# A change to a kernel

A Trainium2 kernel in raw Bass. Each change is traced through the code before it is run; then its result is given, and at the end why.

## The inputs

From the reference program:

~~~python
kernel_name = 'mk_gnn_preln_d2_gnn_r8_077df8'
~~~

The reference program's inputs, by name, type and shape:

~~~text
x: float32 [6250, 256]
src: int32 [206250]
dst: int32 [206250]
edge_attr_10: float32 [206250, 10]
edge_attr_4: float32 [206250, 4]
edge_weight: float32 [206250]
L0_gnn_w1: float32 [256, 256]
L0_gnn_gamma1: float32 [256]
L0_gnn_beta1: float32 [256]
L0_gnn_w2: float32 [256, 256]
L0_gnn_eps_weight: float32 [1]
L0_gnn_gamma_h: float32 [256]
L0_gnn_beta_h: float32 [256]
L1_gnn_w_00_0: float32 [64, 64]
L1_gnn_w_11_0: float32 [64, 64]
L1_gnn_w_01_1: float32 [64, 64]
L1_gnn_w_10_1: float32 [64, 64]
L1_gnn_fc_w1: float32 [10, 64]
L1_gnn_fc_w2: float32 [64, 1]
~~~

## The kernel

This version passes the check below. Parts that the changes do not touch are left out, as marked.

~~~python
import concourse.bass as bass
from concourse import mybir
from concourse.alu_op_type import AluOpType as ALU
from contextlib import ExitStack
N, E, D, MUL = 6250, 206250, 256, 64
P = 128
J = 4
# ... lines 8 to 13 stand in the diff
NPAD = PAIRS * 2 * P
FAR = 8192
CH = 400
NCH = NPAD // CH
LAST = N - (NCH - 1) * CH
TILE_ROOM = 6 * 2 * D
EMB, HID = 10, 64
KROUND = 256
# ... lines 22 to 24 left out
DST_TILES = -(-SB // P)
f32, i32, bf16 = mybir.dt.float32, mybir.dt.int32, mybir.dt.bfloat16
ACT = mybir.ActivationFunctionType
AX = mybir.AxisListType
FEATURES = [MUL + 3 * i for i in range(MUL)] + list(range(MUL)) + [MUL + 3 * i + v for v in (1, 2) for i in range(MUL)]
# ... lines 30 to 33 left out
class Memory:
    def __init__(self, nc, ctx):
        def sb(name, shape, dt=f32):
            return ctx.enter_context(nc.sbuf_tensor(name, shape, dt))
# ... lines 38 to 43 left out
        at = [3 * NPAD]
# ... lines 45 to 48 left out
        self.w_edge = part((SB + 1) * J)
        self.attr = part(SB * J * 4).rearrange("p (t j c) -> p t j c", j=J, c=4)
        self.w1T = part(2 * D).rearrange("p (k o) -> p k o", k=2)
        self.w2T = part(2 * D).rearrange("p (k o) -> p k o", k=2)
        self.emb = part(SLOTS * P).rearrange("p (u e) -> p u e", u=SLOTS)
        self.hid = part(2 * 2 * P).rearrange("p (b q e) -> p b q e", b=2, q=2)
        self.fc1 = part(4 * HID)
# ... lines 56 to 58 left out
        self.rows = sb("rows", [P, SLOTS, J, D])
        self.idx = sb("idx", [P, SLOTS, J], i32)
# ... lines 61 to 64 left out
        self.rel = sb("rel", [P, SB + 1, J])
        self.coef = sb("coef", [P, SB + 1, J, 4])
        self.sel = sb("sel", [P, 2, J, 4, W])
        self.stage = self.coef[:, 0:2 * 5 * 2 * P // (4 * J), :, :].rearrange("p (b x) j c -> p b (x j c)", b=2)\
# ... lines 69 to 74 left out
        self.dst_f, self.dst_z = tiles[:, 0], tiles[:, 1]
# ... lines 76 to 83 left out
        self.rounds_i = sb("rounds_i", [1, 1], i32)
        self.iota0 = sb("iota0", [P, W])
        self.iota = sb("iota", [P, W])
        self.wk = sb("wk", [P, 5, D])
        self.fc2 = sb("fc2", [P, 2])
# ... lines 89 to 91 left out
        self.bn_par = sb("bn_par", [P, 4, 2])
        self.eps_w = sb("eps_w", [P, 1])
# ... lines 94 to 110 left out
        self.ps = [ctx.enter_context(nc.psum_tensor(f"bank{i}", [P, 512], f32)) for i in range(8)]
# ... lines 112 to 117 left out
def sems(nc, ctx, *names):
    return [ctx.enter_context(nc.semaphore(n)) for n in names]
def pair_rows(table, i):
    return table[bass.ds(i * (2 * P), 2 * P), :].rearrange("(a p) f -> p a f", p=P)
def at(i, *steps):
    return isinstance(i, int) and i in steps
def node_pairs(eng, step, peeled=2, unroll=2):
    assert PAIRS % unroll == 1 and peeled % unroll == 0
    for i in range(peeled):
        step(i, i % unroll, i // unroll, i < 2)
    with eng.Fori(peeled // unroll, PAIRS // unroll) as s:
        for b in range(unroll):
            step(unroll * s + b, b, s, False)
    step(PAIRS - 1, 0, PAIRS // unroll, False)
def variance(nc, m, dve, chain, var_ready, mark, i, b, src):
    nc.vector.bn_stats(m.st6[:, b, 0, :], src[:, 0, :])
    nc.vector.bn_stats(m.st6[:, b, 1, :], src[:, 1, :]).then_inc(chain, 1)
    dve.wait_ge(chain, 2 * i + 1)
    dve.sem_inc(mark, 1)
    nc.vector.bn_aggr(m.tmv[:, b, 0, :], m.st6[:, b, 0, :])
    nc.vector.bn_aggr(m.tmv[:, b, 1, :], m.st6[:, b, 1, :]).then_inc(var_ready, 1)
def norm_factors(nc, m, dve, chain, std_ready, ready, i, b, factors_read):
    if factors_read is not None:
        dve.wait_ge(factors_read, i - 1)
    dve.wait_ge(std_ready, i + 1)
    nc.vector.reciprocal(m.rstd[:, b, :], m.std[:, b, :]).then_inc(chain, 1)
    dve.wait_ge(chain, 2 * i + 2)
    nc.vector.scalar_tensor_tensor(m.nmr[:, b, :], m.tmv[:, b, :, 0], -1.0, m.rstd[:, b, :],
                                   ALU.mult, ALU.mult).then_inc(ready, 1)
# ... lines 147 to 163 stand in the diff
        hT_bank = [m.ps[b] for b in range(2)]
        g_bank = [m.ps[2 + b] for b in range(2)]
        gT_bank = [m.ps[4 + b] for b in range(2)]
        spans, bases = m.ps[6], m.ps[7]
        x_t, h_t, xh_t, g_t = m.x_in, m.tile_a[:, 2:4], m.tile_b[:, 0:2], m.tile_b[:, 2:4]
        half = PAIRS // 2
        alpha = (2.0 * MUL) ** -0.5
        @block.sync
        def _(sp):
            def store_g(i, b):
                sp.wait_ge(g_sb, i + 1)
                sp.sem_inc(mark_s, 1)
                sp.dma_start(pair_rows(m.g_tab, i), g_t[:, b]).then_inc(g_out[b], 16)
            def store_xh(i, b):
# ... lines 178 to 192 stand in the diff
                store_g(i, i % 2)
            for sem in (xh_out, g_out):
                sp.wait_ge(sem[0], 16 * (half + 1))
                sp.wait_ge(sem[1], 16 * half)
        @block.vector
        def _(dve):
            steps = [0]
            def link(ins):
                steps[0] += 1
                ins.then_inc(tail, 1)
                dve.wait_ge(tail, steps[0])
# ... lines 204 to 208 left out
            def step(i, u, s, first):
                b = u % 2
                dve.wait_ge(x_in[u], 16 * s + 16)
                variance(nc, m, dve, chain, var_ready, mark_d, i, b, x_t[u])
                norm_factors(nc, m, dve, chain, std_ready, factors, i, b, None if first else h_ready)
                if not at(i, 0):
                    hT_out(i - 1, 1 - b, first or at(i, 2))
                aside(i)
            def aside(i):
                for k in range(DST_TILES):
                    if at(i, k + 1):
                        dve.wait_ge(dst_in[k], 16)
                        link(nc.vector.tensor_copy(m.dst_f[:, k, :], m.dst_f[:, k, :].bitcast(i32)))
                    if at(i, k + 2):
                        link(nc.vector.scalar_tensor_tensor(m.dst_z[:, k, :], m.dst_f[:, k, :], float(FAR),
                                                            m.dst_f[:, k, :], ALU.is_lt, ALU.mult))
                        nc.vector.tensor_reduce(m.colmin[:, k:k + 1], m.dst_f[:, k, :], AX.X, ALU.min)
                    if at(i, k + 3):
                        link(nc.vector.tensor_reduce(m.colspan[:, k:k + 1], m.dst_z[:, k, :], AX.X, ALU.max))
                if at(i, DST_TILES + 3):
                    dve.wait_ge(constants, 3)
                    link(nc.vector.tensor_tensor(m.colspan[:, :], m.colspan[:, :], m.colmin[:, :], ALU.subtract))
                    for k in range(DST_TILES):
                        for diag, col in ((m.diag_span, m.colspan), (m.diag_min, m.colmin)):
                            last = nc.vector.tensor_scalar(diag[:, P * k:P * (k + 1)], m.ident[:, :], col[:, k:k + 1],
                                                           None, ALU.mult)
                    last.then_inc(col_ready, 1)
                if at(i, DST_TILES + 4):
                    dve.wait_ge(small_in, 16 * 5)
                    nc.vector.tensor_scalar_mul(m.fc2[:, :], m.fc2[:, :], SILU_NORM / HID ** 0.5 / NEIGHBOURS ** 0.5)
                    link(nc.vector.tensor_scalar_mul(m.wk[:, :, :], m.wk[:, :, :], alpha))
                    for k, part, column, name in WK_BLOCKS:
                        if name == "w_11_0":
                            block_of_k = m.wk[MUL * part:MUL * (part + 1), k, MUL * column:MUL * (column + 1)]
                            nc.vector.tensor_scalar_mul(block_of_k, block_of_k, 3.0 ** -0.5)
                if at(i, DST_TILES + 5):
                    dve.wait_ge(spread, 1)
                    dve.wait_ge(constants, 5)
                    link(nc.vector.tensor_scalar_min(m.base_bc[:, :], bases[:, 0:DST_TILES * P], float(NPAD - W)))
                    link(nc.vector.tensor_reduce(m.spanmax[:, :], spans[:, 0:DST_TILES * P], AX.X, ALU.max))
                if at(i, DST_TILES + 6):
# ... lines 250 to 256 stand in the diff
                    link(nc.vector.tensor_tensor(m.rel[:, 0:SB, :], m.rel[:, 0:SB, :],
                                                 m.base_bc[:, 0:SB].unsqueeze(2).to_broadcast([P, SB, J]), ALU.subtract))
                    nc.vector.tensor_scalar_add(m.rel[:, SB, :], m.rel[:, 0, :], -float(W))
            node_pairs(dve, step, peeled=12, unroll=4)
# ... lines 261 to 278 stand in the diff
                    act.wait_ge(gT_ready, i - 1)
                    act.wait_ge(g_out[b], 16 * stored)
                nc.scalar.activation(g_t[:, b], g_bank[b][:, :].rearrange("p (a f) -> p a f", a=2), ACT.Copy).then_inc(g_sb, 1)
            def first_addend(i, b):
                act.wait_ge(gT_ready, i + 1)
                act.sem_inc(mark_a, 1)
                nc.scalar.activation(m.agg3[:, 0:2, bass.ds(i * (2 * P), 2 * P)],
                                     gT_bank[b][:, :].rearrange("p (k n) -> p k n", k=2), ACT.Copy,
                                     scale=m.eps_w[:, 0:1]).then_inc(addend, 1)
            def step(i, u, s, first):
                b = u % 2
                root(nc, m, act, var_ready, std_ready, i, b)
                act.wait_ge(factors, i + 1)
                if not first:
                    act.wait_ge(hT_ready, i - 1)
                    act.wait_ge(xh_ready, i - 1)
                for a in range(2):
                    last = nc.scalar.activation(h_t[:, b, a, :], x_t[u][:, a, :], ACT.Relu,
                                                bias=m.nmr[:, b, a:a + 1], scale=m.rstd[:, b, a:a + 1])
                last.then_inc(h_ready, 1)
                if not first:
                    g_evac(i - 2, b, 2 * s + u // 2 - 1, at(i, 2, 3))
                if not (first or at(i, 2)):
                    first_addend(i - 3, 1 - b)
            act.wait_ge(constants, 2)
            act.wait_ge(early_in, 32)
# ... lines 305 to 311 left out
        def _(pe):
            def transpose_h(i, b, first):
# ... lines 314 to 316 left out
                pe.sem_inc(mark_pe, 1)
                for a in range(2):
                    for k in range(2):
                        last = nc.tensor.transpose(hT_bank[b][:, 2 * P * k + P * a:2 * P * k + P * (a + 1)],
                                                   h_t[:, b, a, P * k:P * (k + 1)], m.ident[:, :])
                last.then_inc(hT_ready, 1)
            def multiply(i, b, first):
# ... lines 324 to 326 left out
                pe.sem_inc(mark_pe, 1)
                for a in range(2):
                    for k in range(2):
                        last = nc.tensor.matmul(g_bank[b][:, D * a:D * (a + 1)],
                                                m.hT[:, b, 2 * P * k + P * a:2 * P * k + P * (a + 1)],
                                                m.w1T[:, k, :], start=(k == 0), stop=(k == 1))
                last.then_inc(g_ready, 1)
            def transpose_g(i, b, first):
# ... lines 335 to 337 left out
                pe.sem_inc(mark_pe, 1)
                for a in range(2):
                    for k in range(2):
                        last = nc.tensor.transpose(gT_bank[b][:, 2 * P * k + P * a:2 * P * k + P * (a + 1)],
                                                   g_t[:, b, a, P * k:P * (k + 1)], m.ident[:, :])
                last.then_inc(gT_ready, 1)
            def step(i, u, s, first):
                b = u % 2
                transpose_h(i, b, first)
                if not at(i, 0):
                    multiply(i - 1, 1 - b, first or at(i, 2))
                if not first:
                    transpose_g(i - 2, b, at(i, 2, 3))
                if at(i, DST_TILES + 3):
                    pe.wait_ge(col_ready, 1)
                    nc.tensor.matmul(spans[:, 0:DST_TILES * P], m.ones[:, :], m.diag_span, start=True, stop=True)
                    nc.tensor.matmul(bases[:, 0:DST_TILES * P], m.ones[:, :], m.diag_min, start=True, stop=True).then_inc(spread, 1)
            pe.wait_ge(constants, 4)
            pe.wait_ge(early_in, 32)
            node_pairs(pe, step, peeled=8, unroll=4)
# ... lines 358 to 361 left out
        def _(pool):
            nc.gpsimd.memset(m.dst_f[:, DST_TILES - 1, :], 0.0).then_inc(constants, 1)
            nc.gpsimd.memset(m.eps_bn[:, :], EPS).then_inc(constants, 1)
            nc.gpsimd.memset(m.ident[:, :], 0.0).then_inc(made, 1)
            pool.wait_ge(made, 1)
            nc.gpsimd.affine_select(out=m.ident[:, :], in_=m.ident[:, :], compare_op=ALU.not_equal, fill=1.0,
                                    base=0, pattern=[[-1, P]], channel_multiplier=1).then_inc(constants, 1)
            nc.gpsimd.memset(m.ones[:, :], 1.0).then_inc(constants, 1)
            nc.gpsimd.iota(m.iota0[:, :], pattern=[[1, W]], base=0, channel_multiplier=0,
                           allow_small_or_imprecise_dtypes=True)
            nc.gpsimd.iota(m.thresh[:, :], pattern=[[W, KROUND]], base=W, channel_multiplier=0,
                           allow_small_or_imprecise_dtypes=True).then_inc(constants, 1)
            def step(i, u, s, first):
                b = u % 2
                pool.wait_ge(h_ready, i + 1)
                if not first:
                    pool.wait_ge(xh_out[b], 16 * (2 * s + u // 2))
                pool.sem_inc(mark_p, 1)
                nc.gpsimd.tensor_tensor(xh_t[:, b], x_t[u], h_t[:, b], ALU.add).then_inc(xh_ready, 1)
# ... lines 381 to 392 stand in the diff
    ctx = ExitStack()
    with ctx:
        names = ("idx_landed", "emb_landed", "rows_landed")
        idx_landed, emb_landed, rows_landed = (sems(nc, ctx, *(f"{tag}{n}{u}" for u in range(SLOTS))) for n in names)
        (sel_ready, sums_ready, sums_sb, sumsT_ready, added, hid_ready, hid_sb, rad_ready, rad_sb, chain, mask_ready,
         mark_d, mark_pe, mark_p, mark_s) = sems(nc, ctx, *(tag + n for n in (
             "sel_ready", "sums_ready", "sums_sb", "sumsT_ready", "added", "hid_ready", "hid_sb", "rad_ready",
             "rad_sb", "chain", "mask_ready", "mark_d", "mark_pe", "mark_p", "mark_s")))
        block = ctx.enter_context(nc.Block())
        width = W if first else 4 * W
        sums = [m.ps[b][0:width, 0:D] for b in range(2)]
        sumsT = [m.ps[2 + b][:, 0:3 * W] for b in range(2)]
        hidden = [m.ps[4 + b][:, 0:2 * P] for b in range(2)]
# ... lines 406 to 435 stand in the diff
                    pe.wait_ge(hid_sb, g + SLOTS - 1)
                    pe.sem_inc(mark_pe, 1)
                    for q in range(2):
# ... lines 439 to 445 stand in the diff
                for j in range(J):
                    sel = m.sel0[:, b, j, :] if first else m.sel[:, b, j, :, :].rearrange("p c n -> p (c n)")
                    last = nc.tensor.matmul(sums[b], sel, m.rows[:, u, j, :], start=(j == 0), stop=(j == J - 1))
                last.then_inc(sums_ready, 1)
                if first:
                    pe.wait_ge(hid_sb, g + SLOTS + 1)
                    pe.wait_ge(rad_sb, g + 1)
                    pe.sem_inc(mark_pe, 1)
                    for q in range(2):
                        last = nc.tensor.matmul(radial[b][:, 2 * q:2 * q + 2], m.hid[:, b, q, :], m.fc2[:, :],
                                                start=True, stop=True)
                    last.then_inc(rad_ready, 1)
                pe.wait_ge(added, g + 1)
                pe.sem_inc(mark_pe, 1)
                if first:
                    for j in range(J):
                        nc.tensor.matmul(sumsT[b][:, 2 * W:3 * W], m.ones_b[:, :], m.maskb[:, b, j, :],
                                         start=(j == 0), stop=(j == J - 1))
                pe.wait_ge(sums_sb, g + SLOTS + 1)
                pe.sem_inc(mark_pe, 1)
                if first:
                    for k in range(2):
                        last = nc.tensor.transpose(sumsT[b][:, W * k:W * (k + 1)], sums_out[b][:, P * k:P * (k + 1)],
                                                   m.ident[0:W, 0:W])
                else:
                    for q, (_, (col, _)) in enumerate(PARTS[:4]):
# ... lines 472 to 484 stand in the diff
                    nc.scalar.activation(m.hid[:, b, :, :], hidden[b].rearrange("p (q e) -> p q e", q=2), ACT.Silu,
                                         scale=EMB ** -0.5).then_inc(hid_sb, 1)
                act.wait_ge(sums_ready, g + 1)
                if not first:
                    nc.scalar.activation(sums_out[b][:, D:D + MUL], sums[b][:, MUL:2 * MUL], ACT.Copy)
                nc.scalar.activation(sums_out[b][:, 0:D], sums[b], ACT.Copy).then_inc(sums_sb, 1)
            superblocks(nc, act, m, step)
        @block.vector
        def _(dve):
            dve.sem_inc(added, 2)
            dve.sem_inc(rad_sb, 2)
            def select(t, b, step, masks):
                mask = m.maskb[:, b] if first else m.maskf[:, b]
                rel = m.rel[:, bass.ds(t, 1), :].rearrange("p t j -> p (t j)")
                nc.vector.tensor_tensor(mask, m.iota[:, :].unsqueeze(1).to_broadcast([P, J, W]),
                                        rel.unsqueeze(2).to_broadcast([P, J, W]), ALU.is_equal).then_inc(mask_ready, 1)
                dve.wait_ge(mask_ready, masks + 1)
                if first:
                    w = m.w_edge[:, bass.ds(t * J, J)]
                    nc.vector.tensor_tensor(m.sel0[:, b], mask, w.unsqueeze(2).to_broadcast([P, J, W]),
                                            ALU.mult).then_inc(sel_ready, 1)
                else:
                    c = m.coef[:, bass.ds(t, 1), :, :].rearrange("p t j c -> p (t j) c")
                    nc.vector.tensor_tensor(m.sel[:, b], mask.unsqueeze(2).to_broadcast([P, J, 4, W]),
                                            c.unsqueeze(3).to_broadcast([P, J, 4, W]), ALU.mult).then_inc(sel_ready, 1)
# ... lines 510 to 513 left out
            nc.vector.tensor_copy(m.base_i[:, :], m.base_bc[0:1, 0:SB]).then_inc(chain, 1)
            dve.wait_ge(chain, 1)
            select(0, 0, 0, 0)
            rounds = dve.value_load(m.rounds_i[0:1, 0:1], min_val=1, max_val=KROUND)
            with dve.Fori(0, rounds) as r:
                with dve.Fori(0, STEPS) as i:
                    for u in range(SLOTS):
# ... lines 521 to 523 left out
                        if first:
                            dve.wait_ge(rad_ready, g + 1)
                            dve.sem_inc(mark_d, 1)
                            nc.vector.tensor_tensor(m.coef[:, bass.ds(t, 1), :, :].rearrange("p t j c -> p (t j) c"),
                                                    m.attr[:, bass.ds(t, 1), :, :].rearrange("p t j c -> p (t j) c"),
                                                    radial[b].unsqueeze(2).to_broadcast([P, J, 4]), ALU.mult).then_inc(rad_sb, 1)
# ... lines 530 to 539 left out
                dve.wait_ge(sel_ready, (r + 1) * SB + 1)
                nc.vector.tensor_scalar_add(m.iota[:, :], m.iota[:, :], float(W))
                nc.vector.tensor_scalar(m.base_f[:, :], m.base_f[:, :], float(W), float(NPAD - W),
                                        ALU.add, ALU.min).then_inc(chain, 1)
                dve.wait_ge(chain, 2 * r + 2)
                nc.vector.tensor_copy(m.base_i[:, :], m.base_f[:, :]).then_inc(chain, 1)
                dve.wait_ge(chain, 2 * r + 3)
def batch_factors(nc, m, dve, chain, at0, var_ready, std_ready, gamma, beta):
    for k in range(2):
        last = nc.vector.bn_aggr(m.mv[:, k, :], m.stats[:, k, :, :].rearrange("p c s -> p (c s)"))
    last.then_inc(var_ready, 1)
    dve.wait_ge(std_ready, 1)
    nc.vector.reciprocal(m.scale[:, :], m.tmp2[:, :]).then_inc(chain, 1)
    dve.wait_ge(chain, at0 + 1)
    nc.vector.tensor_tensor(m.scale[:, :], m.scale[:, :], m.bn_par[:, gamma, :], ALU.mult).then_inc(chain, 1)
    dve.wait_ge(chain, at0 + 2)
    nc.vector.tensor_tensor(m.tmp2[:, :], m.mv[:, :, 0], m.scale[:, :], ALU.mult).then_inc(chain, 1)
    dve.wait_ge(chain, at0 + 3)
    return nc.vector.tensor_tensor(m.shift[:, :], m.bn_par[:, beta, :], m.tmp2[:, :], ALU.subtract)
def second_product(nc, m):
    ctx = ExitStack()
    with ctx:
        (relu_ready, mm_ready, out_sb, stats_done, chain, deg_moved, norm_early, norm_late, deg_floor, deg_root, deg_ready, scale_ready, var1, std1,
         var2, std2, mark_d, mark_pe) = sems(nc, ctx, *("p_" + n for n in (
# ... lines 564 to 578 left out
        def _(sp):
# ... lines 580 to 585 left out
            sp.dma_start(m.deg[:, 0:early], m.norm_row[:, 0:early].to_broadcast([P, early])).then_inc(norm_early, 16)
            sp.dma_start(m.deg[:, early:NPAD], m.norm_row[:, early:NPAD].to_broadcast([P, NPAD - early])).then_inc(norm_late, 16)
# ... lines 588 to 592 left out
        def _(pe):
            def step(c, b, first, real):
                pe.wait_ge(relu_ready, c + 1)
                if not first:
                    pe.wait_ge(out_sb, c - 1)
                pe.sem_inc(mark_pe, 1)
                for k in range(2):
                    for q in range(2):
                        last = nc.tensor.matmul(banks[b][k], m.w2T[:, q, P * k:P * (k + 1)],
                                                m.agg3[:, q, bass.ds(c * CH, CH)], start=(q == 0), stop=(q == 1))
                last.then_inc(mm_ready, 1)
            chunks(pe, step)
        @block.scalar
        def _(act):
# ... lines 607 to 611 left out
            def step(c, b, first, real):
                for k in range(2):
                    chunk = m.agg3[:, k, bass.ds(c * CH, CH)]
                    last = nc.scalar.activation(chunk, chunk, ACT.Relu, bias=m.shift[:, k:k + 1], scale=m.scale[:, k:k + 1])
                last.then_inc(relu_ready, 1)
# ... lines 617 to 620 left out
        def _(dve):
            def statistics(c, real):
                for k in range(2):
                    last = nc.vector.bn_stats(m.stats[:, k, bass.ds(c, 1), :].rearrange("p c s -> p (c s)"),
# ... lines 625 to 634 left out
            batch_factors(nc, m, dve, chain, 0, var1, std1, 0, 1).then_inc(scale_ready, 1)
            def step(c, b, first, real):
                if at(c, 0):
                    dve.wait_ge(norm_early, 16)
                if at(c, 1):
                    dve.wait_ge(norm_late, 16)
                dve.wait_ge(mm_ready, c + 1)
                for k in range(2):
                    last = nc.vector.tensor_tensor(m.agg3[:, k, bass.ds(c * CH, CH)], banks[b][k],
                                                   m.deg[:, bass.ds(c * CH, CH)], ALU.mult)
                last.then_inc(out_sb, 1)
                if not at(c, 0):
                    dve.wait_ge(out_sb, c)
                    dve.sem_inc(mark_d, 1)
                    statistics(c - 1, CH)
# ... lines 650 to 654 left out
def between(nc, m):
    ctx = ExitStack()
    with ctx:
        xh_in, x2_out, h2_out = (sems(nc, ctx, *(f"b_{n}{u}" for u in range(4))) for n in ("xh_in", "x2_out", "h2_out"))
        (relu_ready, turned, x2_ready, var_ready, std_ready, factors, h2_ready, chain, mark_pe, mark_a, mark_d, mark_s) = sems(nc, ctx, *("b_" + n for n in (
# ... lines 660 to 664 left out
        def _(sp):
            def store_x2(i, u):
                sp.wait_ge(x2_ready, i + 1)
                sp.sem_inc(mark_s, 1)
                sp.dma_start(pair_rows(m.x2_tab, i), x2[:, u]).then_inc(x2_out[u], 16)
            def store_h2(i, u):
                sp.wait_ge(h2_ready, i + 1)
                sp.sem_inc(mark_s, 1)
                sp.dma_start(pair_rows(m.h2_tab, i), h2[:, u]).then_inc(h2_out[u], 16)
            def step(i, u, s, first):
                if not at(i, *early):
                    sp.wait_ge(x2_ready, i - 3)
                sp.dma_start(xh[:, u], pair_rows(m.xh_tab, i)).then_inc(xh_in[u], 16)
                if not first:
                    store_x2(i - 2, (u - 2) % 4)
                if not at(i, *early):
                    store_h2(i - 4, u)
# ... lines 682 to 690 left out
        def _(act):
            def norm(i, u, stored):
                act.wait_ge(factors, i + 1)
                if stored is not None:
                    act.wait_ge(h2_out[u], 16 * stored)
                    act.sem_inc(mark_a, 1)
                for a in range(2):
                    last = nc.scalar.activation(h2[:, u, a, :], x2[:, u, a, :], ACT.Relu,
                                                bias=m.nmr[:, u % 2, a:a + 1], scale=m.rstd[:, u % 2, a:a + 1])
                last.then_inc(h2_ready, 1)
            def step(i, u, s, first):
                if not first:
                    act.wait_ge(turned, i - 1)
                    act.sem_inc(mark_a, 1)
                for k in range(2):
                    last = nc.scalar.activation(relu[:, u % 2, k, :], m.agg3[:, k, bass.ds(i * (2 * P), 2 * P)], ACT.Relu,
                                                bias=m.shift[:, k:k + 1], scale=m.scale[:, k:k + 1])
                last.then_inc(relu_ready, 1)
                if not first:
                    norm(i - 2, (u - 2) % 4, None if at(i, 2, 3, 4, 5) else s - (u < 2))
                if not at(i, 0):
                    root(nc, m, act, var_ready, std_ready, i - 1, 1 - u % 2)
# ... lines 713 to 717 left out
        def _(pe):
            def step(i, b, s, first):
                pe.wait_ge(relu_ready, i + 1)
                if not first:
                    pe.wait_ge(x2_ready, i - 1)
                pe.sem_inc(mark_pe, 1)
                for a in range(2):
                    for k in range(2):
                        last = nc.tensor.transpose(m.ps[b][:, D * a + P * k:D * a + P * (k + 1)],
                                                   relu[:, b, k, P * a:P * (a + 1)], m.ident[:, :])
                last.then_inc(turned, 1)
            node_pairs(pe, step)
        @block.vector
        def _(dve):
# ... lines 732 to 734 left out
            def step(i, u, s, first):
                b = u % 2
                if not at(i, *early):
                    dve.wait_ge(h2_ready, i - 3)
                    dve.wait_ge(x2_out[u], 16 * s)
                dve.wait_ge(xh_in[u], 16 * s + 16)
                dve.wait_ge(turned, i + 1)
                nc.vector.tensor_tensor(x2[:, u], m.ps[b][:, :].rearrange("p (a f) -> p a f", a=2), xh[:, u],
                                        ALU.add).then_inc(x2_ready, 1)
                if not at(i, 0):
                    factors_of(i - 1, 1 - b, at(i, 1, 2))
                dve.wait_ge(x2_ready, i + 1)
                dve.sem_inc(mark_d, 1)
                variance(nc, m, dve, chain, var_ready, mark_d, i, b, x2[:, u])
            node_pairs(dve, step, peeled=4, unroll=4)
# ... lines 750 to 758 left out
def output(nc, m, out):
    ctx = ExitStack()
    with ctx:
        x2_in = sems(nc, ctx, "o_x2_in0", "o_x2_in1")
        out_s = sems(nc, ctx, "o_out0", "o_out1")
        staged, mm_ready, y_ready, mark_a, mark_pe, mark_p = sems(
# ... lines 765 to 770 stand in the diff
                if not first:
                    sp.wait_ge(y_ready, i - 1)
                sp.dma_start(m.tile_a[:, b], pair_rows(m.x2_tab, i)).then_inc(x2_in[b], 16)
            node_pairs(sp, step)
        @block.scalar
        def _(act):
            def step(i, b, s, first):
                if not first:
                    act.wait_ge(mm_ready, i - 1)
                    act.sem_inc(mark_a, 1)
                nc.scalar.activation(stage[:, b], m.acc[:, :, bass.ds(i * (2 * P), 2 * P)], ACT.Copy).then_inc(staged, 1)
            node_pairs(act, step)
        @block.tensor
        def _(pe):
            def step(i, b, s, first):
                pe.wait_ge(staged, i + 1)
                if not first:
# ... lines 788 to 796 stand in the diff
        def _(dve):
            def step(i, b, s, first):
                dve.wait_ge(x2_in[b], 16 * s + 16)
                dve.wait_ge(mm_ready, i + 1)
                if not first:
                    dve.wait_ge(out_s[b], 16 * s)
                nc.vector.tensor_tensor(m.tile_b[:, b], m.tile_a[:, b], m.ps[b][:, :].rearrange("p (a f) -> p a f", a=2),
                                        ALU.add).then_inc(y_ready, 1)
            node_pairs(dve, step)
        @block.gpsimd
        def _(pool):
            half = PAIRS // 2
            rest = N - (PAIRS - 1) * 2 * P
            def step(i, b, s, first):
                pool.wait_ge(y_ready, i + 1)
                pool.sem_inc(mark_p, 1)
                if isinstance(i, int) and i == PAIRS - 1:
                    assert rest <= P
                    pool.dma_start(out[i * 2 * P:N, :], m.tile_b[0:rest, b, 0, :]).then_inc(out_s[b], 16)
                else:
                    pool.dma_start(pair_rows(out, i), m.tile_b[:, b]).then_inc(out_s[b], 16)
            node_pairs(pool, step)
            pool.wait_ge(out_s[0], 16 * (half + 1))
            pool.wait_ge(out_s[1], 16 * half)
def build(nc, x, idx_rows, dst_rows, emb_rows, out, **w):
# ... lines 822 to 828 stand in the diff
        sweep(nc, m, 2, m.h2_tab, idx_rows, emb_rows)
        output(nc, m, out)
def kernel(x, src, dst, edge_attr_10, edge_attr_4, edge_weight, L0_gnn_w1, L0_gnn_gamma1, L0_gnn_beta1, L0_gnn_w2,
           L0_gnn_eps_weight, L0_gnn_gamma_h, L0_gnn_beta_h, L1_gnn_w_00_0, L1_gnn_w_11_0, L1_gnn_w_01_1,
           L1_gnn_w_10_1, L1_gnn_fc_w1, L1_gnn_fc_w2):
    import numpy as np
    import concourse.bacc as bacc
    from concourse.bass_utils import run_bass_kernel_spmd
    def superblocked(a, fill=0):
        a = np.asarray(a).reshape(E, -1)
        a = np.pad(a, ((0, SB * SB_EDGES - E), (0, 0)), constant_values=fill)
        return a.reshape(SB, P, J, -1)
    def by_partition(a, again=True):
        if again:
            a = np.concatenate([a, a[:1]], axis=0)
        return np.swapaxes(a, 0, 1).reshape(P, -1)
    def halves(v):
        v = np.asarray(v)
        return np.swapaxes(v.reshape(2, P, -1), 0, 1)
    dst4 = superblocked(dst, FAR)
    fc1 = np.zeros((J * EMB, J * HID), np.float32)
    for j in range(J):
        fc1[EMB * j:EMB * (j + 1), HID * j:HID * (j + 1)] = L1_gnn_fc_w1
    fc2 = np.zeros((P, 2), np.float32)
    for j in range(2):
        fc2[HID * j:HID * (j + 1), j:j + 1] = L1_gnn_fc_w2
    weights = {"w_00_0": L1_gnn_w_00_0, "w_11_0": L1_gnn_w_11_0, "w_01_1": L1_gnn_w_01_1, "w_10_1": L1_gnn_w_10_1}
    wk = np.zeros((P, 5, D), np.float32)
    for k, part, column, name in WK_BLOCKS:
# ... lines 858 to 864 stand in the diff
        "edge_attr_4": by_partition(superblocked(edge_attr_4), again=False),
        "edge_weight": by_partition(superblocked(edge_weight)),
        "w1T": halves(np.asarray(L0_gnn_w1).T[FEATURES, :]),
        "w2T": halves(np.asarray(L0_gnn_w2).T[:, FEATURES]),
        "bn_par": np.stack([halves(v)[..., 0] for v in (
            L0_gnn_gamma1, L0_gnn_beta1, np.asarray(L0_gnn_gamma_h)[FEATURES], np.asarray(L0_gnn_beta_h)[FEATURES])], axis=1),
        "eps": np.asarray(L0_gnn_eps_weight).reshape(1, 1),
        "fc1": fc1, "fc2": fc2, "wk": wk,
# ... lines 873 to 875 left out
    for name, a in arrays.items():
        a = np.ascontiguousarray(a)
        given[f"in_{name}"] = a
        args[name] = nc.dram_tensor(f"in_{name}", a.shape, mybir.dt.from_np(a.dtype), kind="ExternalInput").ap()
    out = nc.dram_tensor("out_y", (N, D), f32, kind="ExternalOutput").ap()
    build(nc, out=out, **args)
    r = run_bass_kernel_spmd(nc, [given], core_ids=[0])
    return np.ascontiguousarray(r.results[0]["out_y"][:, np.argsort(FEATURES)])
~~~

## The check

Each version is built for the chip and then run in the instruction-level simulator with its race detector on. The run must end, and the outputs must be finite and agree with the reference within bounds. A version can fail by a data race, a semaphore race, a deadlock, NaN or inf, wrong values, a read of memory that it has not written, or a refusal by the build. The simulator fills memory that was never written with NaN and refuses most reads of bytes that still belong to an earlier tile. The race detector takes semaphore waits and drains, with what follows from them, as order. Queue order serves between TensorE's matmuls and transposes, except in the row-tile case below; on another engine it does not order a compute instruction's write after an earlier compute instruction's read, whatever the distance. It also counts as data races, when nothing orders them, two engines on one PSUM bank and 32-partition quadrant, reads included; two matmuls from different row tiles of one tiling mode into one bank and quadrant; and two Pool instructions in which different Q7 cores both read or both write the same 16 partitions, the cores being counted from each operand's start partition. A wait on an engine's compute instruction covers its earlier compute instructions. Most reads of SBUF or PSUM bytes last written under another tensor's name are refused, padding included.

## Change 1, to the kernel above

~~~diff
--- before.py
+++ after.py
@@ -8,6 +8,7 @@
 SB_EDGES = P * J
 SLOTS = 4
 SB = -(-(-(-E // SB_EDGES)) // SLOTS) * SLOTS
+REAL_SB = -(-E // SB_EDGES)
 STEPS = SB // SLOTS
 W = 32
 PAIRS = -(-N // (2 * P))
@@ -147,17 +148,17 @@
 def root(nc, m, act, var_ready, std_ready, i, b):
     act.wait_ge(var_ready, i + 1)
     nc.scalar.activation(m.std[:, b, :], m.tmv[:, b, :, 1], ACT.Sqrt, bias=m.eps_bn[:, 0:1]).then_inc(std_ready, 1)
-def prepare(nc, m, w, x, dst_rows):
+def prepare(nc, m, w, x, idx_rows, dst_rows):
     ctx = ExitStack()
     with ctx:
         x_in = sems(nc, ctx, *(f"n_x_in{b}" for b in range(4)))
         dst_in = sems(nc, ctx, *(f"n_dst_in{k}" for k in range(DST_TILES)))
         g_out = sems(nc, ctx, "n_g_out0", "n_g_out1")
         xh_out = sems(nc, ctx, "n_xh_out0", "n_xh_out1")
-        (constants, small_in, early_in, table_in, made, col_ready, spread, chain, tail, var_ready, std_ready,
+        (constants, small_in, early_in, rel_in, table_in, made, col_ready, spread, chain, tail, var_ready, std_ready,
          factors, h_ready, xh_ready, hT_ready, hT_sb, g_ready, g_sb, gT_ready, addend, mark_a, mark_d, mark_pe,
          mark_p, mark_s) = sems(nc, ctx, *("n_" + n for n in (
-             "constants", "small_in", "early_in", "table_in", "made", "col_ready", "spread",
+             "constants", "small_in", "early_in", "rel_in", "table_in", "made", "col_ready", "spread",
              "chain", "tail", "var_ready", "std_ready", "factors", "h_ready", "xh_ready", "hT_ready", "hT_sb",
              "g_ready", "g_sb", "gT_ready", "addend", "mark_a", "mark_d", "mark_pe", "mark_p", "mark_s")))
         block = ctx.enter_context(nc.Block())
@@ -178,15 +179,40 @@
                 sp.wait_ge(xh_ready, i + 1)
                 sp.sem_inc(mark_s, 1)
                 sp.dma_start(pair_rows(m.xh_tab, i), xh_t[:, b]).then_inc(xh_out[b], 16)
+            def tables(i):
+                if at(i, 0):
+                    sp.dma_start(m.w1T, w["w1T"]).then_inc(early_in, 16)
+                    sp.dma_start(m.eps_w[:, :], w["eps"].to_broadcast([P, 1])).then_inc(early_in, 16)
+                if at(i, 3):
+                    sp.wait_ge(constants, 1)
+                    for k in range(DST_TILES):
+                        rows = min(P, SB - P * k)
+                        sp.dma_start(m.dst_f[0:rows, k, :].bitcast(i32), dst_rows[P * k:P * k + rows, :]).then_inc(dst_in[k], 16)
+                if at(i, 4):
+                    sp.dma_start(m.rel[:, :, :].rearrange("p t j -> p (t j)").bitcast(i32), w["dst_slots"]).then_inc(rel_in, 16)
+                if at(i, 5):
+                    for to, name in ((m.w2T, "w2T"), (m.bn_par[:, :, :], "bn_par"), (m.wk[:, :, :], "wk"),
+                                     (m.fc1[0:J * EMB, :], "fc1"), (m.fc2[:, :], "fc2")):
+                        sp.dma_start(to, w[name]).then_inc(small_in, 16)
+                if at(i, 6):
+                    sp.dma_start(m.w_edge, w["edge_weight"]).then_inc(table_in, 16)
+                    sp.dma_start(m.idx[:, :, :], idx_rows[0:SLOTS, :, :].rearrange("t p j -> p t j")).then_inc(table_in, 16)
+                for k in range(4):
+                    if at(i, 8 + k):
+                        n = SB // 4
+                        sp.dma_start(m.attr[:, n * k:n * (k + 1)].rearrange("p t j c -> p (t j c)"),
+                                     w["edge_attr_4"][:, n * k * 4 * J:n * (k + 1) * 4 * J]).then_inc(table_in, 16)
             def step(i, u, s, first):
                 if not at(i, 0, 1, 2, 3):
                     sp.wait_ge(xh_ready, i - 3)
                 sp.dma_start(x_t[u], pair_rows(x, i)).then_inc(x_in[u], 16)
+                tables(i)
                 if not first:
                     store_xh(i - 2, u % 2)
                 if not at(i, 0, 1, 2, 3):
                     store_g(i - 4, u % 2)
-            node_pairs(sp, step, peeled=4, unroll=4)
+            node_pairs(sp, step, peeled=12, unroll=4)
+            sp.wait_ge(table_in, 16 * 6)
             for i in range(PAIRS - 4, PAIRS):
                 if i >= PAIRS - 2:
                     store_xh(i, i % 2)
@@ -250,7 +276,7 @@
                     link(nc.vector.tensor_scalar(m.thresh[:, :], m.thresh[:, :], m.spanmax[:, 0:1], None, ALU.is_le))
                     link(nc.vector.tensor_reduce(m.rounds_f[:, :], m.thresh[:, :], AX.X, ALU.add))
                     nc.vector.tensor_scalar_add(m.rounds_i[0:1, :], m.rounds_f[0:1, :], 1.0)
-                    dve.wait_ge(table_in, 48)
+                    dve.wait_ge(rel_in, 16)
                     rel = m.rel[:, :, :].rearrange("p t j -> p (t j)")
                     link(nc.vector.tensor_copy(rel, rel.bitcast(i32)))
                 if at(i, DST_TILES + 7):
@@ -261,18 +287,6 @@
             hT_out(PAIRS - 1, 0, False)
         @block.scalar
         def _(act):
-            act.dma_start(m.w1T, w["w1T"]).then_inc(early_in, 16)
-            act.dma_start(m.eps_w[:, :], w["eps"].to_broadcast([P, 1])).then_inc(early_in, 16)
-            act.wait_ge(constants, 1)
-            for k in range(DST_TILES):
-                rows = min(P, SB - P * k)
-                act.dma_start(m.dst_f[0:rows, k, :].bitcast(i32), dst_rows[P * k:P * k + rows, :]).then_inc(dst_in[k], 16)
-            act.dma_start(m.rel[:, :, :].rearrange("p t j -> p (t j)").bitcast(i32), w["dst_slots"]).then_inc(table_in, 16)
-            act.dma_start(m.w_edge, w["edge_weight"]).then_inc(table_in, 16)
-            act.dma_start(m.attr.rearrange("p t j c -> p (t j c)"), w["edge_attr_4"]).then_inc(table_in, 16)
-            for to, name in ((m.w2T, "w2T"), (m.bn_par[:, :, :], "bn_par"), (m.wk[:, :, :], "wk"),
-                             (m.fc1[0:J * EMB, :], "fc1"), (m.fc2[:, :], "fc2")):
-                act.dma_start(to, w[name]).then_inc(small_in, 16)
             def g_evac(i, b, stored, first):
                 act.wait_ge(g_ready, i + 1)
                 if not first:
@@ -381,12 +395,18 @@
             node_pairs(pool, step, peeled=4, unroll=4)
             nc.gpsimd.memset(m.ones_b[:, :], 1.0)
             nc.gpsimd.memset(m.deg, 0.0)
-def superblocks(nc, eng, m, body):
+def superblocks(nc, eng, m, body, peel_last=False):
     rounds = eng.value_load(m.rounds_i[0:1, 0:1], min_val=1, max_val=KROUND)
     with eng.Fori(0, rounds) as r:
-        with eng.Fori(0, STEPS) as i:
+        def step(i, u):
+            unfilled = REAL_SB <= SB - SLOTS + u
+            body(r * SB + i * SLOTS + u, i * SLOTS + u, u, r * STEPS + i, r * (STEPS - unfilled) + i)
+        with eng.Fori(0, STEPS - peel_last) as i:
             for u in range(SLOTS):
-                body(r * SB + i * SLOTS + u, i * SLOTS + u, u, r * STEPS + i)
+                step(i, u)
+        if peel_last:
+            for u in range(SLOTS):
+                step(STEPS - 1, u)
 def sweep(nc, m, layer, table, idx_rows, emb_rows):
     first = layer == 1
     tag = f"e{layer}_"
@@ -406,30 +426,39 @@
         radial = [m.ps[6 + b][:, 0:J] for b in range(2)]
         sums_out = [(m.agg_sb0 if first else m.agg_sb)[0:width, b, :] for b in range(2)]
         accs = m.agg3 if first else m.acc
+        padding = range(REAL_SB, SB)
         @block.sync
         def _(sp):
-            def step(g, t, u, n):
-                sp.wait_ge(sums_sb, g + 1)
-                sp.sem_inc(mark_s, 1)
-                sp.dma_start(m.idx[:, u, :], idx_rows[bass.ds(t, 1), :, :].rearrange("t p j -> p (t j)")).then_inc(idx_landed[u], 16)
+            for u in range(SLOTS):
+                sp.sem_inc(idx_landed[u], 16)
+            def step(g, t, u, n, f):
                 if first:
                     sp.wait_ge(hid_sb, g + 1)
                     sp.sem_inc(mark_s, 1)
                     sp.dma_start(m.emb[0:J * EMB, u, :], emb_rows[bass.ds(t, 1), :, :].rearrange("t k e -> k (t e)")).then_inc(emb_landed[u], 16)
+                sp.wait_ge(sums_sb, g + 1 + SLOTS)
+                sp.sem_inc(mark_s, 1)
+                sp.dma_start(m.idx[:, u, :], idx_rows[bass.ds(t + SLOTS, 1), :, :].rearrange("t p j -> p (t j)")).then_inc(idx_landed[u], 16)
             superblocks(nc, sp, m, step)
+            rounds = sp.value_load(m.rounds_i[0:1, 0:1], min_val=1, max_val=KROUND)
+            for u in range(SLOTS):
+                sp.wait_ge(idx_landed[u], rounds * (16 * STEPS) + 16)
+                sp.sem_inc(mark_s, 1)
         @block.gpsimd
         def _(pool):
-            def step(g, t, u, n):
+            def step(g, t, u, n, f):
+                if at(t, *padding):
+                    return
                 pool.wait_ge(idx_landed[u], 16 * n + 16)
                 pool.sem_inc(mark_p, 1)
                 for j in range(J):
                     pool.indirect_dma_start(out=m.rows[:, u, j, :], out_offset=None, in_=table,
                                             in_offset=bass.IndirectOffsetOnAxis(ap=m.idx[:, u, j:j + 1], axis=0),
                                             bounds_check=N - 1, oob_is_err=False).then_inc(rows_landed[u], 16)
-            superblocks(nc, pool, m, step)
+            superblocks(nc, pool, m, step, peel_last=True)
         @block.tensor
         def _(pe):
-            def step(g, t, u, n):
+            def step(g, t, u, n, f):
                 b = u % 2
                 if first:
                     pe.wait_ge(emb_landed[u], 16 * n + 16)
@@ -439,7 +468,8 @@
                         last = nc.tensor.matmul(hidden[b][:, P * q:P * (q + 1)], m.fc1[0:J * EMB, P * q:P * (q + 1)],
                                                 m.emb[0:J * EMB, u, :], start=True, stop=True)
                     last.then_inc(hid_ready, 1)
-                pe.wait_ge(rows_landed[u], 16 * J * (n + 1))
+                if not at(t, *padding):
+                    pe.wait_ge(rows_landed[u], 16 * J * (f + 1))
                 pe.wait_ge(sel_ready, g + 1)
                 pe.wait_ge(sums_sb, g + SLOTS - 1)
                 pe.sem_inc(mark_pe, 1)
@@ -472,13 +502,13 @@
                         last = nc.tensor.transpose(m.ps[2 + b][:, P * q:P * (q + 1)],
                                                    sums_out[b][:, MUL * col:MUL * (col + 2)], m.ident[:, :])
                 last.then_inc(sumsT_ready, 1)
-            superblocks(nc, pe, m, step)
+            superblocks(nc, pe, m, step, peel_last=True)
         @block.scalar
         def _(act):
             act.sem_inc(sums_sb, SLOTS)
             if first:
                 act.sem_inc(hid_sb, SLOTS)
-            def step(g, t, u, n):
+            def step(g, t, u, n, f):
                 b = u % 2
                 if first:
                     act.wait_ge(hid_ready, g + 1)
@@ -765,6 +795,7 @@
             nc, ctx, "o_staged", "o_mm", "o_y", "o_mark_a", "o_mark_pe", "o_mark_p")
         block = ctx.enter_context(nc.Block())
         stage = m.stage
+        wk = m.wk[:, :, :].rearrange("p k (c o) -> p k c o", o=MUL)
         @block.sync
         def _(sp):
             def step(i, b, s, first):
@@ -788,9 +819,10 @@
                     pe.wait_ge(y_ready, i - 1)
                 pe.sem_inc(mark_pe, 1)
                 for a in range(2):
-                    for n, (k, c0, c1) in enumerate(((1, 0, P), (0, P, D), (2, MUL, 3 * MUL), (3, MUL, D), (4, 0, P))):
-                        last = nc.tensor.matmul(m.ps[b][:, D * a + c0:D * a + c1], stage[:, b, k, P * a:P * (a + 1)],
-                                                m.wk[:, k, c0:c1], start=(n == 0), stop=(n == 4))
+                    y = m.ps[b][:, D * a:D * (a + 1)].rearrange("p (c o) -> p c o", o=MUL)
+                    for n, (k, c, every) in enumerate(((1, 0, 1), (0, 2, 1), (2, 1, 1), (3, 1, 2), (4, 0, 1))):
+                        last = nc.tensor.matmul(y[:, c:c + every + 1:every, :], stage[:, b, k, P * a:P * (a + 1)],
+                                                wk[:, k, c:c + every + 1:every, :], start=(n == 0), stop=(n == 4))
                 last.then_inc(mm_ready, 1)
             node_pairs(pe, step)
         @block.vector
@@ -822,7 +854,7 @@
     ctx = ExitStack()
     with ctx:
         m = Memory(nc, ctx)
-        prepare(nc, m, w, x, dst_rows)
+        prepare(nc, m, w, x, idx_rows, dst_rows)
         sweep(nc, m, 1, m.g_tab, idx_rows, emb_rows)
         second_product(nc, m)
         between(nc, m)
@@ -858,7 +890,7 @@
         wk[MUL * part:MUL * (part + 1), k, MUL * column:MUL * (column + 1)] = weights[name]
     arrays = {
         "x": np.pad(np.asarray(x)[:, FEATURES], ((0, NPAD - N), (0, 0))),
-        "idx_rows": superblocked(src)[..., 0],
+        "idx_rows": np.concatenate([superblocked(src)[..., 0], superblocked(src)[:SLOTS, :, :, 0]]),
         "dst_rows": dst4.reshape(SB, SB_EDGES),
         "dst_slots": by_partition(dst4),
         "emb_rows": superblocked(edge_attr_10).transpose(0, 2, 3, 1).reshape(SB, J * EMB, P),
~~~

### Trace

1. The hunks in order.
 - REAL_SB = 403 is new.
 - `prepare` takes `idx_rows` and gains `rel_in`.
 - Sync's `tables(i)` now issues w1T, eps_w, dst_f, rel, w2T, bn_par, wk, fc1, fc2, w_edge, idx and attr. Its loop peels 12 and ends with a wait of `table_in` at 96.
 - Vector waits `rel_in` 16 instead of `table_in` 48.
 - Scalar loses all its table DMAs and its `constants` 1 wait.
 - `superblocks` gains a fifth argument `f` and `peel_last`.
 - Sweep sync prefetches idx four superblocks ahead, presets `idx_landed`, and waits at the end.
 - Pool skips padding, PE skips only its `rows_landed` wait there, and both peel the last step.
 - The output matmuls use strided column blocks.
 - `idx_rows` grows by SLOTS rows.

2. Constants. E/512 = 402.8, so REAL_SB = 403, SB = 404, STEPS = 101 and padding = {403}. PAIRS = 25 and DST_TILES = 4. `unfilled` is `403 <= 400 + u`, true only for u = 3.

3. Can `prepare` deadlock? Sync issues dst_f at step 3, while Vector waits `dst_in[0]` in `aside(1)`. Before step 3 sync passes `store_xh(0)`, which needs `xh_ready` 1. That comes from h of pair 0, whose factors Vector makes in step 0. Sync then waits `constants` 1, from the first Pool memset. All four dst_in are issued there, so Vector proceeds. rel at step 4 needs `xh_ready` 1. The small tables at step 5 need `store_xh(2)` and `store_g(0)`, which pair steps up to about 2 produce; Vector wants `small_in` at step 8 and `rel_in` at step 10. w1T and eps_w go out at step 0 with no wait ahead, so `early_in` reaches 32. No cycle.

4. Peeling: 25 % 4 = 1 and 12 % 4 = 0, so the assertion holds. The loop runs s = 3..5, pairs 12..23, then pair 24. `table_in` receives w_edge, idx and four attr quarters: 6 × 16 = 96, equal to the new wait. The attr quarters cover 101 superblocks each, 1616 columns, with the source sliced likewise. idx slots 0..3 are thus complete before the sweep, under their own tensor name.

5. Does the count `f` match the gathers? For u = 0..2 there are 101 gathers a round and f = 101r + i. For u = 3 Pool gathers at i = 0..99, so 100 per round, and f = 100r + i. PE waits 64(f+1): at r = 0, i = 99 this is 6400, and at r = 1, i = 0 it is 6464, the 101st set. The peeled t is a Python int, so `at(403, 403)` holds on both Pool and PE. The count closes.

6. What does PE multiply at t = 403? rows[:, 3] holds superblock 399's finite rows. The dst of padding is FAR = 8192, and its edges carry zero weight, so the products are zero. For WAR, the next gather into slot 3 (round 1, n = 101) waits `idx_landed[3]` 16·102, whose last DMA sync issues only after `sums_sb` of g = 403. This closes.

7. Ordinary idx prefetch. `sp.sem_inc(idx_landed[u], 16)` serves n = 0. Step n of slot u issues the DMA for n+1 after `sp.wait_ge(sums_sb, g + 1 + SLOTS)`; Scalar presets SLOTS, so this means sums g evacuated. For t = 0: sums 0 came after PE's wait on rows 0, after Pool's gathers that read idx slot 0, after Pool's wait 16. The write of superblock 4's indices is ordered behind the reads. For n = 50, Pool's wait of 816 covers the DMA of step 49, and the DMA of step 50 follows it through rows and sums. Each DMA into a slot is therefore ordered after its predecessor only by way of Pool's wait on `idx_landed`, then `rows_landed`, then `sums_sb`.

8. Does that chain survive the padding step? Slot 3 at the end of a round:
 - Step t = 399 (n = 99): sync, after sums 399, issues `m.idx[:, 3, :]` from row 403. Its completion brings `idx_landed[3]` to 16 + 1600 = 1616.
 - Pool at t = 403 runs `if at(t, *padding): return` before `pool.wait_ge(idx_landed[u], ...)`. Nobody waits for 1616.
 - PE at t = 403 skips `rows_landed`; it waits on sel, `sums_sb` and, in the first layer, the embedding and radial waits. Scalar evacuates and increments `sums_sb`.
 - Sync at t = 403 (n = 100) waits `sums_sb` 403 + 5 and issues another DMA into `m.idx[:, 3, :]` from row 407.
 Two DMAs write the same bytes, and no wait on the first stands before the second.

9. Could something else cover the first DMA? In layer 1 the embedding DMAs of steps 400 to 403 follow it on the same sync queue, and PE waits on `emb_landed`. The Trainium skill's DMA page says that completion is not FIFO per issuing engine and that two DMAs through one engine are not ordered in their writes; the completion semaphore is the ordering an author has. In layer 2 there is not even an embedding DMA. Between the two DMAs sync has waits on `sums_sb`, `hid_sb` and nothing on idx. The sync wait `rounds * (16 * STEPS) + 16` comes after both, as does Pool's next wait of slot 3 at 1632. The suspicion stands: a write-after-write on m.idx slot 3, in every round of both sweeps.

10. Is it also a semaphore race? Both later waits, 1632 in Pool and 1632 for one round in sync, require all increments issued so far, 16 + 16·101. No partial mixture meets them, so the semaphore itself is sound; the bytes are what lies unordered.

11. Bounds and carry-over. t + SLOTS reaches 407 and idx_rows has 404 + 4 = 408 rows. Rows 404..407 repeat superblocks 0..3, right for the next round and for layer 2. Sync's final waits make them land before the block ends.

12. Could the sweep stall from serialisation? PE step g needs the embedding of g, which sync issues before its wait on sums g. Gather g+4 needs idx issued after sums g. No cycle.

13. Output: c = 0, 2, 1, 1, 0 with `every` 1, 1, 1, 2, 1 gives columns 0:128, 128:256, 64:192, blocks 1 and 3, and 0:128. Only k = 3 loses block 2; WK_BLOCKS is in left-out lines, though the change is right if that block of wk is zero. The output stays within one bank, in 64-column runs, the rhs matching in shape. The first matmul of each half starts, as before, after the other half is complete.

14. Forecast: the preparation, counts and bounds close. The fault met on any schedule is the missing wait between the index DMA for padding superblock 403 and the one for row 407 in slot 3, first seen at the end of sweep 1's first round. The detector should report unordered writes to `idx`. The remaining doubt is whether same-queue DMAs are granted order there.

Verdict before the run: it fails with a data race (chance of passing: 13 in 100).

### Result

The version failed with a data race.

~~~text
RaceCondition: Single-core race (core 0)
WRITE(idx) without proper synchronization with prior op WRITE(idx) that updates e1_idx_landed3 to 1616, but this WRITE only waited on e1_idx_landed3 >= 1600. Both are SDMA packets (numbered per (queue, engine) ring, over the whole run, in the order their producers registered them): prior is packets on HWDGE queue of SP (qSPDynamicHW) engines 0,1,2,3,4,5,6,7,8,9,10,11,12,13,14,15 (#892 on engine 0); current is packets on HWDGE queue of SP (qSPDynamicHW) engines 0,1,2,3,4,5,6,7,8,9,10,11,12,13,14,15 (#900 on engine 0): same ring (engine 0), but no packet from #892 up to (not including) #900 carr [cut]
Prior Instruction I-1328 :  SP DMACopy out=[dt.int32@idx_set+12:[[16, 128], [1, 4]], R64[SP_bcreg0_lo:SP_bcreg0_hi]] in=[dt.int32@in_idx_rows_set:R[SP_tmp_1326][[4, 128], [1, 4]], R64[SP_bcreg0_lo:SP_bcreg0_hi]] queue=qSPDynamicHW mode=Copy oob_is_err=True cce_op=AluOpType.bypass single_packet=False ant_dge_precooked=True  update:S[e1_idx_landed3]+=16
Current Instruction I-1328 :  SP DMACopy out=[dt.int32@idx_set+12:[[16, 128], [1, 4]], R64[SP_bcreg0_lo:SP_bcreg0_hi]] in=[dt.int32@in_idx_rows_set:R[SP_tmp_1326][[4, 128], [1, 4]], R64[SP_bcreg0_lo:SP_bcreg0_hi]] queue=qSPDynamicHW mode=Copy oob_is_err=True cce_op=AluOpType.bypass single_packet=False ant_dge_precooked=True  update:S[e1_idx_landed3]+=16
~~~

## Trying a fix

Step 8 found this fault: the prior WRITE(idx), bringing `e1_idx_landed3` to 1616, is superblock 399's prefetch; the current one is padding step 403's, ordered only through 1600. Sync can wait 1616 itself; moving Pool's wait above its return would not reach `sums_sb`.

~~~diff
--- before.py
+++ after.py
@@ -438,4 +438,5 @@
                     sp.dma_start(m.emb[0:J * EMB, u, :], emb_rows[bass.ds(t, 1), :, :].rearrange("t k e -> k (t e)")).then_inc(emb_landed[u], 16)
                 sp.wait_ge(sums_sb, g + 1 + SLOTS)
+                sp.wait_ge(idx_landed[u], 16 * n + 16)
                 sp.sem_inc(mark_s, 1)
                 sp.dma_start(m.idx[:, u, :], idx_rows[bass.ds(t + SLOTS, 1), :, :].rearrange("t p j -> p (t j)")).then_inc(idx_landed[u], 16)
~~~

Before the DMA of step n a slot holds the preset 16 plus 16n, so the wait is reachable and counts every earlier write; at n = 100 it asks 1616. Each later increment follows the counted ones, so Pool's waits stay sound, and both sweeps share the line. The older DMAs need nothing from sync, so no cycle arises. What remains is a fault hidden in later rounds, or in the output if a dropped block of `wk` is not zero. Chance of passing: 88 in 100.

The patched version passed the check.

The pass confirms the cause: the added wait cures the race. It changes order only at the padding step; elsewhere the gathers and `sums_sb` already gave it. Sync gives up nothing of the prefetch but the freedom to issue there before the older DMA has landed. No other printed place needs mending. The simulator's pass is for these inputs, the zero block of `wk` rests on left-out lines, and the patched version was not run on a chip.

## Why change 1 failed

The deciding rule is in the Trainium skill's DMA page: two DMAs on one queue or engine are not ordered in their writes, and only the full completion count shows that the data has landed. Before the change Pool waited for the index DMA of every superblock, padding included, and PE waited for its gathers. A chip is exposed too: if the older write landed last, slot 3 would keep row 403's indices instead of row 407's (not run). The gap of several steps makes that likely rare.

The trace in hindsight. The forecast was right, by the real cause. Step 8 decided it, and step 9 closed the alternatives.

Step 3 is incomplete at "rel at step 4 needs `xh_ready` 1": that is the wait of step 4 itself, but sync's step 3 has already passed `store_xh(1, ...)`, which waits for `xh_ready` 2. Its conclusion of no cycle stands, since Vector makes factors 2 before its `dst_in[0]` wait.

The doubt in step 14, whether same-queue DMAs are granted order, is settled: their writes are not. Step 13 rested on left-out `WK_BLOCKS`; the failing run does not settle it, but the patched version keeps those matmuls and passed.

To carry over. When a change skips a consumer's step for padding while its producer still issues the DMA, check whether the skipped wait was also what ordered that DMA before the next write to the same slot.
